# A change to a kernel

A Trainium2 kernel in raw Bass. Each change is traced through the code before it is run; then its result is given, and at the end why.

## The inputs

From the reference program:

~~~python
kernel_name = 'mk_vit_tower_d1_tok_img2048_r4_d8a93a'
~~~

The reference program's inputs, by name, type and shape:

~~~text
x: float32 [64, 64, 64, 2]
L0_tok_A: float32 [64, 64, 64, 2]
L0_tok_B: float32 [64, 64, 2]
L0_tok_log_dt: float32 [64, 1]
L0_attn_Wq: float32 [2048, 512]
L0_attn_Wk: float32 [2048, 512]
L0_attn_Wv: float32 [2048, 512]
L0_attn_Wo: float32 [512, 2048]
L0_ffn_Wg: float32 [512, 8]
L0_ffn_bg: float32 [8]
L0_ffn_Wgate: float32 [6, 512, 256]
L0_ffn_bgate: float32 [6, 256]
L0_ffn_Wup: float32 [6, 512, 256]
L0_ffn_bup: float32 [6, 256]
L0_ffn_Wdown: float32 [6, 256, 512]
L0_ffn_bdown: float32 [6, 512]
L0_ffn_Ws_up: float32 [512, 512]
L0_ffn_bs_up: float32 [512]
L0_ffn_Ws_down: float32 [512, 512]
L0_ffn_bs_down: float32 [512]
~~~

## The kernel

This version passes the check below. Parts that the changes do not touch are left out, as marked.

~~~python
from contextlib import ExitStack
import numpy as np
import concourse.bass as bass
from concourse import mybir
f32 = mybir.dt.float32
f32r = mybir.dt.float32r
ALU = mybir.AluOpType
ACT = mybir.ActivationFunctionType
AX = mybir.AxisListType.X
P = 128
HD, NS, SEQ, CH = 64, 64, 512, 64
QH, GH = 16, 4
NQ, NG = HD // QH, QH // GH
INV = 10
DBL = 8
XC = 2 ** DBL
D, NHEAD, DH = 512, 16, 128
KC = D // P
TOK = CH * HD
HALVES = 2
TH = TOK // HALVES
TG = 512
NTG, TPG = TH // TG, TG // P
NT = TH // P
T = HD
NEXP, TOPK, HID = 8, 6, 256
NSH = 2
HC = HID // P
ITEMS = NHEAD + TOPK + NSH
SCALE = float(DH) ** -0.5
MASKED = -1e30
EPS = 1e-5
WCOLS = 2 * KC * HID + HC * D
ACOLS = 3 * KC * DH + D
SCOLS = KC * HID + HC * D
class Steps:
    def __init__(self, names):
        self.at = {n: i + 1 for i, n in enumerate(names)}
        self.n = len(names)
    def after(self, q, *name):
        return q * self.n + self.at[name]
def ssm_steps():
    G = range(NG)
# ... lines 44 to 68 left out
def ssm_program(nc, ins, hbuf, m, s):
    PE, DV, AC = ssm_steps()
    SR = m["zmat"]
    ET = m["zmat_t"]
    lo, hi = slice(0, 64), slice(64, 128)
    def grp(g):
        return slice(g * GH, (g + 1) * GH)
    def bank_a(g):
        return m["bank"][g][:, :]
    def bank_b(g):
        return m["bank"][NG + g][:, :]
    def a4(g, cols):
        return bank_a(g)[:, 0:GH * cols].rearrange("p (h c) -> p h c", h=GH)
    def b4(g, cols):
        return bank_b(g)[:, 0:GH * cols].rearrange("p (h c) -> p h c", h=GH)
    def heads(q):
        return bass.ds(q * QH, QH)
    def half_dt(q, cols, count=QH, at=0):
        return m["hdt"][:, bass.ds(q * QH + at, count)].unsqueeze(2).to_broadcast([P, count, cols])
    def sync(e, after_first):
        e.dma_start(m["hdt"][:, :], ins["log_dt"].partition_broadcast(P)).then_inc(s["small_in"][0], 16)
        e.dma_start(m["b_all"][:, 0:HD], ins["b"]).then_inc(s["small_in"][1], 16)
        def load(q):
            for k, (dst, src) in enumerate(((m["a_all"], "a"), (m["at_all"], "at"), (m["c_all"], "c"))):
                e.dma_start(dst[:, heads(q), :], ins[src][:, heads(q), :]).then_inc(s["ssm_in"][k], 16)
# ... lines 94 to 113 left out
    def vector(e):
# ... lines 115 to 123 left out
        with e.Fori(0, NQ) as q:
# ... lines 125 to 141 left out
            for g in range(NG):
                e.wait_ge(s["act"], AC.after(q, "G", g))
                v.tensor_reduce(m["rowsum"][:, grp(g)], SR[:, grp(g), 0:128], axis=AX, op=ALU.add,
                                apply_absolute_value=True).then_inc(s["dve"], 1)
            e.wait_ge(s["norm_ready"], q + 1)
            v.reciprocal(m["alpha"][:, :], m["norm"][:, :]).then_inc(s["link"], 1)
            e.wait_ge(s["link"], links * q + 4)
            for g in range(NG):
# ... lines 150 to 153 left out
                v.tensor_tensor(SR[:, grp(g), 0:128], m["ident"][:, :].unsqueeze(1).to_broadcast([P, GH, 128]),
                                SR[:, grp(g), 0:128], ALU.subtract).then_inc(s["dve"], 1)
# ... lines 156 to 171 left out
            def transposed(j, g):
                e.wait_ge(s["pe"], PE.after(q, "T", j, g))
                v.tensor_copy(ET[:, grp(g), :], b4(g, 128)).then_inc(s["dve"], 1)
# ... lines 175 to 198 left out
    def scalar(e, beside_inverse):
        c = nc.scalar
        e.wait_ge(s["small_in"][0], 16)
        c.activation(m["hdt"][:, :], m["hdt"][:, :], ACT.Exp).then_inc(s["link_a"], 1)
        e.wait_ge(s["link_a"], 1)
        c.activation(m["hdt"][:, :], m["hdt"][:, :], ACT.Copy, scale=0.5).then_inc(s["dt_ready"], 1)
        def rotate(z):
            c.activation(z[lo, :, 64:128], z[hi, :, 0:64], ACT.Copy, scale=-1.0)
            return c.activation(z[hi, :, 64:128], z[lo, :, 0:64], ACT.Copy)
        with e.Fori(0, NQ) as q:
            for g in range(NG):
                e.wait_ge(s["dve"], DV.after(q, "B", g))
                rotate(SR[:, grp(g), :]).then_inc(s["act"], 1)
            for g in range(NG):
                e.wait_ge(s["dve"], DV.after(q, "G", g))
                rotate(SR[:, grp(g), :]).then_inc(s["act"], 1)
            beside_inverse(q)
            for k in range(INV - 1):
                for g in range(NG):
                    e.wait_ge(s["dve"], DV.after(q, "S", k, g))
                    rotate(SR[:, grp(g), :]).then_inc(s["act"], 1)
            for g in range(NG):
                e.wait_ge(s["dve"], DV.after(q, "P", g))
                rotate(SR[:, grp(g), :]).then_inc(s["act"], 1)
            for j in range(DBL):
                n = 2 ** j
                for g in range(NG):
                    e.wait_ge(s["dve"], DV.after(q, "K", j, g))
                    rotate(SR[:, grp(g), :]).then_inc(s["act"], 1)
                    if n < 64:
                        c.activation(SR[:, grp(g), 128 + n:128 + 2 * n], a4(g, 128)[:, :, 64:64 + n],
                                     ACT.Copy).then_inc(s["act"], 1)
                    elif n == 64:
                        c.activation(m["xk"][:, grp(g), 0:n], SR[:, grp(g), 128:192], ACT.Copy)
                        c.activation(m["xk"][:, grp(g), n:2 * n], a4(g, 128)[:, :, 64:128], ACT.Copy).then_inc(s["act"], 1)
                    else:
                        c.activation(m["xk"][:, grp(g), n:2 * n], b4(g, n), ACT.Copy).then_inc(s["act"], 1)
            for g in range(NG):
                e.wait_ge(s["pe"], PE.after(q, "Y", g))
                c.activation(m["cy"][:, grp(g), 64:128], a4(g, 128)[:, :, 0:64], ACT.Copy).then_inc(s["act"], 1)
            e.wait_ge(s["outb_free"], q + 1)
            for g in range(NG):
                e.wait_ge(s["pe"], PE.after(q, "F", g))
                c.activation(m["outb"][:, g * GH + 2:g * GH + 4, :],
                             bank_b(g).rearrange("p (h c) -> p h c", h=2), ACT.Copy).then_inc(s["act"], 1)
    def gpsimd(e, beside_inverse):
        with e.Fori(0, NQ) as q:
            e.wait_ge(s["dve"], DV.after(q, "rowsum", NG - 1))
            e.sem_inc(s["turn_pool"], 1)
            nc.gpsimd.partition_all_reduce(m["norm"][:, :], m["rowsum"][:, :], P,
                                           bass.bass_isa.ReduceOp.max).then_inc(s["norm_ready"], 1)
            beside_inverse(q)
    def tensor(e):
        mm = nc.tensor.matmul
        def s_and_third(h):
            return SR[:, h, :].rearrange("p (b c) -> p b c", b=3)[:, 0:3:2, :]
        with e.Fori(0, NQ) as q:
# ... lines 256 to 272 left out
            def transpose(j, g):
                if j == 0:
                    e.wait_ge(s["act"], AC.after(q, "P", g))
                else:
                    e.wait_ge(s["dve"], DV.after(q, "K", j - 1, g))
                    e.wait_ge(s["act"], AC.after(q, "X", j - 1, g))
                for i in range(GH):
                    last = nc.tensor.transpose(b4(g, 128)[:, i, :], SR[:, g * GH + i, 0:128], m["ident"][:, :])
                last.then_inc(s["pe"], 1)
# ... lines 282 to 291 left out
            for j in range(DBL):
                n = 2 ** j
                for g in range(NG):
                    e.wait_ge(s["dve"], DV.after(q, "b", g) if j == 0 else DV.after(q, "T", j, g))
                    for i in range(GH):
                        h = g * GH + i
# ... lines 298 to 307 left out
            for g in range(NG):
                e.wait_ge(s["act"], AC.after(q, "X", DBL - 1, g))
                for i in range(GH):
                    h = g * GH + i
                    last = mm(a4(g, 128)[:, i, :], SR[:, h, 0:128], m["cy"][:, h, :], start=True, stop=True)
                last.then_inc(s["pe"], 1)
            for g in range(NG):
                e.wait_ge(s["act"], AC.after(q, "Y", g))
                for i in range(GH):
                    h = g * GH + i
                    bank = bank_a(g) if i < 2 else bank_b(g)
                    last = mm(bank[:, (i % 2) * XC:(i % 2 + 1) * XC], m["cy"][:, h, :], m["xk"][:, h, :],
                              start=True, stop=True)
                last.then_inc(s["pe"], 1)
    return dict(sync=sync, store=store, vector=vector, scalar=scalar, gpsimd=gpsimd, tensor=tensor)
def token_program(nc, ins, hbuf, wscr, out, m, s):
    HU, VU = NHEAD * NTG, (TOPK + NSH) * NTG
    BQ, BK, BV, BS, BT, BY, BO0, BO1 = (m["bank"][i][:, :] for i in range(8))
    BO = [BO0, BO1, BT, BY]
    BL = [BO0, BO1]
    BR = [BT, BY]
    BG, BU = [BQ, BV], [BK, BS]
    def tile_cols(t):
        return slice(t * P, (t + 1) * P)
    def group_cols(tg):
        return slice(tg * TG, (tg + 1) * TG)
    def pairs(bank):
        return bank.rearrange("p (i c) -> p i c", i=TPG)
    def w_proj(k, which):
        return slice((which * KC + k) * DH, (which * KC + k + 1) * DH)
    W_OUT = slice(3 * KC * DH, ACOLS)
    def w_hid(k, which, j):
        at = (which * KC + k) * HID + j * P
        return slice(at, at + P)
    def w_down(j, shared):
        at = (1 if shared else 2) * KC * HID + j * D
        return slice(at, at + D)
    def three(out_ap, hi, lo, rhi, rlo, start, stop):
        nc.tensor.matmul(out_ap, hi, rhi, start=start, stop=False)
        nc.tensor.matmul(out_ap, hi, rlo, start=False, stop=False)
        return nc.tensor.matmul(out_ap, lo, rhi, start=False, stop=stop)
    def split_hi(dst, src):
        return nc.scalar.activation(dst, src, ACT.Copy)
    def split_lo(dst, src, hi):
        return nc.vector.tensor_tensor(dst, src, hi.bitcast(f32), ALU.subtract)
    def pieces(cols):
        step = -(-cols // 3 // P) * P
        return [(a, min(a + step, cols)) for a in range(0, cols, step)]
    def item_hi(e, n, par, cols, k):
        a, b = pieces(cols)[k]
        e.wait_ge(s["raw_loaded"], 16 * (n + 1))
        e.wait_ge(s["o_done"], 16 * (n - 1) + 1)
        nc.scalar.activation(m["whi"][:, par, a:b], m["raw"][:, a:b], ACT.Copy).then_inc(s["w_hi"], 1)
    def item_lo(e, n, par, cols, bias, between=()):
        for k, (a, b) in enumerate(pieces(cols)):
            e.wait_ge(s["w_hi"], 3 * n + k + 1)
            last = nc.gpsimd.tensor_tensor(m["wlo"][:, par, a:b], m["raw"][:, a:b],
                                           m["whi"][:, par, a:b].bitcast(f32), ALU.subtract)
            if bias and k == 2:
                last = nc.gpsimd.tensor_copy(m["ebias"][:, par, 0:bias], m["raw"][:, cols:cols + bias])
            if k < len(between):
                between[k]()
        last.then_inc(s["w_ready"], 1)
    def norm_group(hf, phase, tg):
        return (hf * 2 + phase) * NTG + tg
    def dve_stats(e, hf, phase, tg):
        v, g = nc.vector, norm_group(hf, phase, tg)
        if phase == 0:
            e.wait_ge(s["acc_loaded"][tg], 16 * (hf + 1))
        else:
            e.wait_ge(s["o_added"], 4 * (hf * (HU + VU) + HU - NTG + tg + 1) + 4)
        for i in range(TPG):
            last = v.bn_stats(m["stats"][:, i, :], m["acc"][:, tg * TPG + i, :])
        last.then_inc(s["ln_stats"], 1)
        e.wait_ge(s["ln_stats"], g + 1)
        e.sem_inc(s["turn_dve"], 1)
        for i in range(TPG):
            last = v.bn_aggr(m["mean_var"][:, i, :], m["stats"][:, i, :])
        last.then_inc(s["ln_aggr"], 1)
    def dve_normalise(e, hf, phase, tg, i):
        g = norm_group(hf, phase, tg)
        if i == 0:
            e.wait_ge(s["ln_rstd"], g + 1)
            e.sem_inc(s["turn_dve"], 1)
        e.wait_ge(s["xn_turned"], g * TPG + i + 1)
        e.sem_inc(s["turn_dve"], 1)
        nc.vector.tensor_scalar(m["xn"][:, i % 2, :], m["acc"][:, tg * TPG + i, :], m["mean_var"][:, i, 0:1],
                                m["rstd"][:, i:i + 1], ALU.subtract, ALU.mult).then_inc(s["xn_ready"], 1)
    def dve_norm(e, hf, phase, tg, i):
        tile = norm_group(hf, phase, tg) * TPG + i
        e.wait_ge(s["x_hi"], tile + 1)
        cols = tile_cols(tg * TPG + i)
        split_lo(m["xlo"][:, :, cols], pairs(BL[i % 2]), m["xhi"][:, :, cols]).then_inc(s["x_split"], 1)
    def dve_norm_alone(e, hf, phase, tg):
        dve_normalise(e, hf, phase, tg, 0)
        if phase == 1:
            dve_gate(e, hf, tg - 1)
        for i in range(TPG):
            if i + 1 < TPG:
                dve_normalise(e, hf, phase, tg, i + 1)
            dve_norm(e, hf, phase, tg, i)
    def dve_gate(e, hf, tg):
        e.wait_ge(s["gate_turned"], hf * NTG + tg + 1)
        nc.vector.tensor_tensor(m["gate"][:, tg * TPG:(tg + 1) * TPG, :],
                                BO1[:, 0:TPG * NEXP].rearrange("p (t x) -> p t x", t=TPG),
                                m["bg"][:, :].unsqueeze(1).to_broadcast([P, TPG, NEXP]), ALU.add).then_inc(s["gate_read"], 1)
    def pool_norm(e, hf, phase, tg):
        p, g = nc.gpsimd, norm_group(hf, phase, tg)
        e.wait_ge(s["ln_aggr"], g + 1)
        e.sem_inc(s["turn_pool"], 1)
        p.tensor_scalar(m["var_eps"][:, :], m["mean_var"][:, :, 1], EPS, None, ALU.add).then_inc(s["ln_eps"], 1)
        e.wait_ge(s["ln_eps"], g + 1)
        p.tensor_tensor(m["rstd"][:, :], m["var_eps"][:, :], m["neg_half"][:, :], ALU.pow).then_inc(s["ln_rstd"], 1)
    def act_norm(e, hf, phase, tg, i):
        e.wait_ge(s["xn_turned"], norm_group(hf, phase, tg) * TPG + i + 3)
        split_hi(m["xhi"][:, :, tile_cols(tg * TPG + i)], pairs(BL[i % 2])).then_inc(s["x_hi"], 1)
    def pe_norm(e, hf, phase, tg, i):
        tile = norm_group(hf, phase, tg) * TPG + i
        e.wait_ge(s["xn_ready"], tile + 1)
        e.wait_ge(s["x_split"], tile + 1)
        for k in range(KC):
            last = nc.tensor.transpose(pairs(BL[i % 2])[:, k, :], m["xn"][:, i % 2, tile_cols(k)], m["ident"][:, :])
        last.then_inc(s["xn_turned"], 1)
    def pe_gate(e, hf, tg):
        e.wait_ge(s["x_split"], (norm_group(hf, 1, tg) + 1) * TPG + 2)
        for k in range(KC):
            last = three(BO0[0:NEXP, :], m["wg_hi"][:, k, :], m["wg_lo"][:, k, :], m["xhi"][:, k, group_cols(tg)],
                         m["xlo"][:, k, group_cols(tg)], k == 0, k == KC - 1)
        last.then_inc(s["gate_done"], 1)
    def act_gate(e, hf, tg):
        e.wait_ge(s["gate_done"], hf * NTG + tg + 1)
        nc.scalar.activation(m["gate_t"][0:NEXP, :], BO0[0:NEXP, :], ACT.Copy).then_inc(s["gate_copied"], 1)
    def pe_turn_gate(e, hf, tg):
        e.wait_ge(s["gate_copied"], hf * NTG + tg + 1)
        e.sem_inc(s["turn_pe"], 1)
        for i in range(TPG):
            last = nc.tensor.transpose(BO1[:, i * NEXP:(i + 1) * NEXP], m["gate_t"][0:NEXP, tile_cols(i)],
                                       m["ident"][0:NEXP, 0:NEXP])
        last.then_inc(s["gate_turned"], 1)
    def norms_beside(step):
        inside = {("start", 0): (0, 1), ("first", 0): (0, 2), ("first", 1): (0, 3)}
        inside.update({("last", 5 + tg): (1, tg) for tg in range(3)})
        after = {("start", 0): (0, 2), ("first", 0): (0, 3)}
        after.update({("last", 4 + tg): (1, tg) for tg in range(NTG)})
        return inside.get(step), after.get(step)
    def pe_project(e, which, bank, free, done, u, n, hf, tg, par):
        if which == 1:
            e.wait_ge(s["w_ready"], n + 1)
            e.wait_ge(s["x_split"], hf * 2 * NT + (tg + 1) * TPG + 2)
        e.wait_ge(free, u + 1)
        for k in range(KC):
            w = w_proj(k, which)
            last = three(bank, m["whi"][:, par, w], m["wlo"][:, par, w], m["xhi"][:, k, group_cols(tg)],
                         m["xlo"][:, k, group_cols(tg)], k == 0, k == KC - 1)
        last.then_inc(done, 1)
    def pe_scores(e, u):
        e.wait_ge(s["q_ready"], u + 2)
        e.wait_ge(s["k_ready"], u + 2)
        e.wait_ge(s["s_read"], u + 1)
        for i in range(TPG):
            c = tile_cols(i)
            last = nc.tensor.matmul(BS[:, c], m["qt"][:, c], m["kt"][:, c], start=True, stop=True)
        last.then_inc(s["s_done"], 1)
    def pe_turn_v(e, u):
        e.wait_ge(s["vt_copied"], u + 1)
        for i in range(TPG):
            last = nc.tensor.transpose(BV[:, tile_cols(i)], m["vt"][:, tile_cols(i)], m["ident"][:, :])
        last.then_inc(s["v_turned"], 1)
    def pe_turn_p(e, u, w):
        e.wait_ge(s["p_ready"], u + 1)
        e.wait_ge(s["o_added"], 4 * w + 3)
        for i in range(TPG):
            last = nc.tensor.transpose(BT[:, tile_cols(i)], m["prob"][:, i, :], m["ident"][:, :])
        last.then_inc(s["p_turned"], 1)
    def pe_mix(e, u, w):
        e.wait_ge(s["pt_ready"], u + 1)
        e.wait_ge(s["v_ready"], u + 2)
        e.wait_ge(s["o_added"], 4 * w + 4)
        for i in range(TPG):
            c = tile_cols(i)
            last = nc.tensor.matmul(BY[:, c], m["v"][:, c], m["pt"][:, c], start=True, stop=True)
        last.then_inc(s["y_done"], 1)
    def pe_out(e, u, w, par):
        e.wait_ge(s["y_split"], u + 1)
        for i in range(TPG):
            e.wait_ge(s["o_added"], 4 * w + i + 1)
            c = tile_cols(i)
            three(BO[i], m["yhi"][:, c], m["ylo"][:, c], m["whi"][:, par, W_OUT], m["wlo"][:, par, W_OUT],
                  True, True).then_inc(s["o_done"], 1)
    def over_heads(hf, step):
        step("start", 0, 0)
        for k in range(2 * NTG):
            step("first", 0, k)
        yield
        for k in range(2 * NTG):
            step("last", NHEAD // 2 - 1, k)
    def pe_attention(e, hf):
        def step(where, pair, k):
            first, last = where == "start", where == "last" and k == 2 * NTG - 1
            beside, _ = norms_beside((where, k))
            at = pair * 2 * NTG + k
            u, w = hf * HU + at, hf * (HU + VU) + at
            par, nxt, npar, ntg = k // NTG, u + 1, (k + 1) // NTG % 2, (k + 1) % NTG
            nn = hf * ITEMS + pair * 2 + (k + 1) // NTG
            if first:
                nxt, npar, ntg, nn = u, 0, 0, hf * ITEMS
            gates = beside[1] - 1 if beside and beside[0] == 1 and beside[1] else None
            if not last:
                pe_project(e, 1, BK, s["k_ready"], s["k_done"], nxt, nn, hf, ntg, npar)
            if not first:
                pe_turn_p(e, u, w)
            if gates is not None:
                pe_gate(e, hf, gates)
            if not last:
                pe_project(e, 0, BQ, s["q_ready"], s["q_done"], nxt, nn, hf, ntg, npar)
            if gates is not None:
                pe_turn_gate(e, hf, gates)
            if not first:
                pe_mix(e, u, w)
            if not last:
                pe_scores(e, nxt)
            if gates is not None:
                e.wait_ge(s["gate_read"], hf * NTG + gates + 1)
            if beside:
                pe_norm(e, hf, *beside, 0)
                pe_norm(e, hf, *beside, 1)
            if not last:
                pe_project(e, 2, BV, s["v_ready"], s["v_done"], nxt, nn, hf, ntg, npar)
            if beside:
                pe_norm(e, hf, *beside, 2)
                pe_norm(e, hf, *beside, 3)
                e.wait_ge(s["x_split"], (norm_group(hf, *beside) + 1) * TPG + 2)
            if not first:
                pe_out(e, u, w, par)
            if not last:
                pe_turn_v(e, nxt)
# ... lines 544 to 550 left out
    def act_attention(e, hf):
        def step(where, pair, k):
            first, last = where == "start", where == "last" and k == 2 * NTG - 1
            beside, _ = norms_beside((where, k))
            u = hf * HU + pair * 2 * NTG + k
            nxt = u if first else u + 1
            gates = beside[1] - 1 if beside and beside[0] == 1 and beside[1] else None
            if not first:
                e.wait_ge(s["p_turned"], u + 1)
                nc.scalar.activation(m["pt"][:, :], BT, ACT.Copy).then_inc(s["pt_ready"], 1)
            if gates is not None:
                act_gate(e, hf, gates)
            if not first and k % NTG < 3:
                cols = WCOLS if where == "last" and k >= NTG else ACOLS
                item_hi(e, hf * ITEMS + pair * 2 + k // NTG + 1, (k // NTG + 1) % 2, cols, k % NTG)
            if not last:
                e.wait_ge(s["q_done"], nxt + 1)
                nc.scalar.activation(m["qt"][:, :], BQ, ACT.Copy).then_inc(s["q_ready"], 1)
            if not first:
                e.wait_ge(s["y_done"], u + 1)
                split_hi(m["yhi"][:, :], BY).then_inc(s["y_hi"], 1)
            if beside:
                act_norm(e, hf, *beside, 0)
                act_norm(e, hf, *beside, 1)
            if not last:
                e.wait_ge(s["row_sub"], nxt + 1)
                nc.scalar.activation(m["sm"][:, :, :], m["sm"][:, :, :], ACT.Exp).then_inc(s["p_exp"], 1)
                e.wait_ge(s["v_done"], nxt + 1)
                nc.scalar.activation(m["vt"][:, :], BV, ACT.Copy).then_inc(s["vt_copied"], 1)
            if beside:
                act_norm(e, hf, *beside, 2)
                act_norm(e, hf, *beside, 3)
        units = over_heads(hf, step)
        next(units)
        with e.Fori(1, NHEAD // 2 - 1) as pair:
            for k in range(2 * NTG):
                step("", pair, k)
        for _ in units:
            pass
    def add_output(e, w, tg, i):
        t = tg * TPG + i
        e.wait_ge(s["o_done"], 4 * w + i + 2)
        nc.vector.tensor_tensor(m["acc"][:, t, :], m["acc"][:, t, :], BO[i], ALU.add).then_inc(s["o_added"], 1)
    def dve_attention(e, hf):
        v = nc.vector
        rows = (slice(0, T), slice(T, P))
        def step(where, pair, k):
            first, last = where == "start", where == "last" and k == 2 * NTG - 1
            beside, after = norms_beside((where, k))
            at = pair * 2 * NTG + k
            u, w = hf * HU + at, hf * (HU + VU) + at
            nxt, tg = (u if first else u + 1), k % NTG
            gates = beside[1] - 1 if beside and beside[0] == 1 and beside[1] else None
            if not last:
                e.wait_ge(s["k_done"], nxt + 1)
                v.tensor_copy(m["kt"][:, :], BK).then_inc(s["k_ready"], 1)
            if beside:
                dve_normalise(e, hf, *beside, 0)
                dve_normalise(e, hf, *beside, 1)
            if gates is not None:
                dve_gate(e, hf, gates)
            if not first:
                e.wait_ge(s["y_hi"], u + 1)
                split_lo(m["ylo"][:, :], BY, m["yhi"][:, :]).then_inc(s["y_split"], 1)
            if not last:
                e.wait_ge(s["s_done"], nxt + 1)
                for r in rows:
                    got = v.scalar_tensor_tensor(m["sm"][r, :, :], pairs(BS)[r, :, r], SCALE,
                                                 m["mask"][r, :].unsqueeze(1).to_broadcast([T, TPG, T]),
                                                 ALU.mult, ALU.add)
                got.then_inc(s["s_read"], 1)
                e.wait_ge(s["s_read"], nxt + 2)
                v.tensor_reduce(m["rmax"][:, :], m["sm"][:, :, :], axis=AX, op=ALU.max).then_inc(s["row_max"], 1)
                e.wait_ge(s["row_max"], nxt + 1)
                v.tensor_tensor(m["sm"][:, :, :], m["sm"][:, :, :], m["rmax"][:, :].unsqueeze(2).to_broadcast([P, TPG, T]),
                                ALU.subtract).then_inc(s["row_sub"], 1)
            if beside:
                dve_norm(e, hf, *beside, 0)
                dve_norm(e, hf, *beside, 1)
                dve_normalise(e, hf, *beside, 2)
                dve_normalise(e, hf, *beside, 3)
            if not last:
                e.wait_ge(s["p_exp"], nxt + 1)
                v.tensor_reduce(m["rsum"][:, :], m["sm"][:, :, :], axis=AX, op=ALU.add).then_inc(s["row_sum"], 1)
                e.wait_ge(s["row_sum"], nxt + 1)
                v.reciprocal(m["rinv"][:, :], m["rsum"][:, :]).then_inc(s["row_inv"], 1)
                e.wait_ge(s["row_inv"], nxt + 1)
                if not first:
                    e.wait_ge(s["p_turned"], u + 1)
                for r in rows:
                    got = v.tensor_tensor(m["prob"][r, :, r], m["sm"][r, :, :],
                                          m["rinv"][r, :].unsqueeze(2).to_broadcast([T, TPG, T]), ALU.mult)
                got.then_inc(s["p_ready"], 1)
            if beside:
                dve_norm(e, hf, *beside, 2)
                dve_norm(e, hf, *beside, 3)
            if not first:
                for i in range(TPG):
                    add_output(e, w, tg, i)
            if not last:
                e.wait_ge(s["v_turned"], nxt + 1)
                v.tensor_copy(m["v"][:, :], BV).then_inc(s["v_ready"], 1)
            if after:
                dve_stats(e, hf, *after)
# ... lines 655 to 663 left out
    RT = NT // 2
    def dve_route(e, hf, part):
        tiles = slice(part * RT, (part + 1) * RT)
        v = nc.vector
        made = [0]
        def link(op):
            made[0] += 1
            op.then_inc(s["route"], 1)
            e.wait_ge(s["route"], (hf * 2 + part) * ROUTE_END + made[0])
        e.wait_ge(s["gate_read"], hf * NTG + 2 * (part + 1))
        gate = m["gate"][:, tiles, :]
        by_e = gate.unsqueeze(3).to_broadcast([P, RT, NEXP, NEXP])
        by_j = gate.unsqueeze(2).to_broadcast([P, RT, NEXP, NEXP])
        link(v.tensor_tensor(m["before"][:, :, :, :], by_j, by_e, ALU.is_gt))
        link(v.tensor_tensor(m["ties"][:, :, :, :], by_j, by_e, ALU.is_equal))
        link(v.tensor_tensor(m["ties"][:, :, :, :], m["ties"][:, :, :, :],
                             m["tri"][:, :, :].unsqueeze(1).to_broadcast([P, RT, NEXP, NEXP]), ALU.mult))
        link(v.tensor_tensor(m["before"][:, :, :, :], m["before"][:, :, :, :], m["ties"][:, :, :, :], ALU.add))
        link(v.tensor_reduce(m["keep"][:, tiles, :], m["before"][:, :, :, :], axis=AX, op=ALU.add))
        link(v.tensor_scalar(m["keep"][:, tiles, :], m["keep"][:, tiles, :], TOPK - 0.5, None, ALU.is_lt))
        link(v.tensor_reduce(m["gmax"][:, tiles], gate, axis=AX, op=ALU.max))
        link(v.tensor_tensor(gate, gate, m["gmax"][:, tiles].unsqueeze(2).to_broadcast([P, RT, NEXP]), ALU.subtract))
        e.wait_ge(s["gate_exp"], hf * 2 + part + 1)
        link(v.tensor_tensor(gate, gate, m["keep"][:, tiles, :], ALU.mult))
        link(v.tensor_reduce(m["gmax"][:, tiles], gate, axis=AX, op=ALU.add))
        link(v.reciprocal(m["gmax"][:, tiles], m["gmax"][:, tiles]))
        link(v.tensor_tensor(m["w8"][:, tiles, 0:TOPK], gate[:, :, 0:TOPK],
                             m["gmax"][:, tiles].unsqueeze(2).to_broadcast([P, RT, TOPK]), ALU.mult))
        link(v.tensor_copy(m["w8hi"][:, tiles, :], m["w8"][:, tiles, :]))
        e.wait_ge(s["w_turned"], hf * NTG + 2 * part + 1)
        link(v.tensor_copy(m["ws"][:, :, 0:NEXP], m["w8hi"][:, tiles, :].bitcast(f32)))
        link(v.tensor_tensor(m["ws"][:, :, 32:32 + NEXP], m["w8"][:, tiles, :], m["w8hi"][:, tiles, :].bitcast(f32), ALU.subtract))
        link(v.tensor_copy(m["ws"][:, :, 64:64 + NEXP], m["w8hi"][:, tiles, :].bitcast(f32)))
        link(v.tensor_copy(m["ws"][:, :, 96:96 + NEXP], m["w8"][:, tiles, :]))
        assert made[0] == ROUTE_END
    ROUTE_SUB, ROUTE_END = 8, 17
    def act_gate_exp(e, hf, part):
        tiles = slice(part * RT, (part + 1) * RT)
        e.wait_ge(s["route"], (hf * 2 + part) * ROUTE_END + ROUTE_SUB)
        nc.scalar.activation(m["gate"][:, tiles, :], m["gate"][:, tiles, :], ACT.Exp).then_inc(s["gate_exp"], 1)
    def act_weights(e, hf, tg):
        e.wait_ge(s["w_turned"], hf * NTG + tg + 2)
        if tg >= 2:
            e.wait_ge(s["w_out"][tg - 2], 16 * (hf + 1))
        nc.scalar.activation(m["w3t"][:, group_cols(tg)], BR[tg % 2], ACT.Copy)
        nc.scalar.activation(m["w8t"][96:128, tg % 2, :], BR[tg % 2][96:128, :], ACT.Copy).then_inc(s["wt_ready"], 1)
    def pe_turn_weights(e, hf, part):
        e.wait_ge(s["route"], (hf * 2 + part + 1) * ROUTE_END)
        for tg in (2 * part, 2 * part + 1):
            if part:
                e.wait_ge(s["wt_ready"], hf * NTG + tg - 1)
            else:
                e.sem_inc(s["turn_pe"], 1)
            for i in range(TPG):
                last = nc.tensor.transpose(BR[tg % 2][:, tile_cols(i)], m["ws"][:, (tg % 2) * TPG + i, :], m["ident"][:, :])
            last.then_inc(s["w_turned"], 1)
    def pe_hidden(e, v, r, n, hf, tg, par, shared, chunks=range(HC)):
        e.wait_ge(s["w_ready"], n + 1)
        e.wait_ge(s["x_split"], hf * 2 * NT + NT + (tg + 1) * TPG + 2)
        for j in chunks:
            for which, bank, done in ((0, BG[j], s["g_done"]), (1, BU[j], s["u_done"])):
                if which and shared:
                    continue
                if which:
                    e.wait_ge(s["u_used"], 2 * r + j + 1)
                else:
                    e.wait_ge(s["g_used"], 2 * v + j + 1)
                for k in range(KC):
                    c = w_hid(k, which, j)
                    last = three(bank, m["whi"][:, par, c], m["wlo"][:, par, c], m["xhi"][:, k, group_cols(tg)],
                                 m["xlo"][:, k, group_cols(tg)], k == 0, k == KC - 1)
                last.then_inc(done, 1)
    def pe_down(e, v, w, k8, par, shared, bias=False):
        slot = k8 % 2
        e.wait_ge(s["hid_split"], 2 * v + 4)
        for i in range(TPG):
            e.wait_ge(s["o_added"], 4 * w + i + 1)
            c = tile_cols(i)
            if bias:
                nc.tensor.matmul(BO[i], m["w3t"][:, tile_cols(k8 % NTG * TPG + i)], m["bd3"][:, :], start=True, stop=False)
            for j in range(HC):
                d = w_down(j, shared)
                last = three(BO[i], m["hhi"][:, slot, j, c], m["hlo"][:, slot, j, c], m["whi"][:, par, d],
                             m["wlo"][:, par, d], j == 0 and not bias, j == HC - 1)
            last.then_inc(s["o_done"], 1)
    def pe_first_norm(e, hf, w):
        e.wait_ge(s["o_added"], 4 * w + 2)
        e.sem_inc(s["turn_pe"], 1)
        for i in range(TPG):
            pe_norm(e, hf, 0, 0, i)
        e.wait_ge(s["x_split"], (norm_group(hf, 0, 0) + 1) * TPG + 2)
        e.sem_inc(s["turn_pe"], 1)
    def act_first_norm(e, hf):
        for i in range(TPG):
            act_norm(e, hf, 0, 0, i)
    def pe_experts(e, hf):
        v0, w0, r0, n0 = hf * VU, hf * (HU + VU) + HU, hf * TOPK * NTG, hf * ITEMS + NHEAD
        def step(at, item, k, shared, next_shared, last=False):
            if not last:
                pe_hidden(e, v0 + at + 1, r0 + at + 1, n0 + item + (1 if k % NTG == NTG - 1 else 0), hf,
                          (k + 1) % NTG, (k + 1) // NTG % 2, next_shared)
            else:
                pe_first_norm(e, hf + 1, w0 + at)
            pe_down(e, v0 + at, w0 + at, k, k // NTG, shared, bias=shared and k >= NTG)
        with e.Fori(0, 2) as pair:
            for k in range(8):
                step(pair * 8 + k, pair * 2 + k // NTG, k, False, False)
        for k in range(8):
            step(16 + k, 4 + k // NTG, k, False, k == 7)
        for k in range(8):
            step(24 + k, 6 + k // NTG, k, True, True, last=k == 7)
    def act_experts(e, hf):
        v0, r0, n0 = hf * VU, hf * TOPK * NTG, hf * ITEMS + NHEAD
        def hidden(at, k, shared):
            silu(at, k)
            split(at, k, shared)
        def silu(at, k):
            par, v = k // NTG, v0 + at
            for j in range(HC):
                e.wait_ge(s["g_done"], 2 * v + j + 1)
                e.wait_ge(s["hid_split"], 2 * v + j + 1)
                nc.scalar.activation(m["sg"][:, j, :], BG[j], ACT.Silu,
                                     bias=m["ebias"][:, par, j:j + 1]).then_inc(s["g_used"], 1)
        def split(at, k, shared):
            slot, v, r = k % 2, v0 + at, r0 + at
            for j in range(HC):
                if shared:
                    e.wait_ge(s["g_used"], 2 * v + j + 3)
                else:
                    e.wait_ge(s["hd_ready"], 2 * r + j + 5)
                split_hi(m["hhi"][:, slot, j, :], m["sg"][:, j, :]).then_inc(s["hid_hi"], 1)
        def step(at, item, k, next_shared, cols, last=False):
            if not last:
                hidden(at + 1, (k + 1) % 8, next_shared)
            else:
                act_first_norm(e, hf + 1)
            if k % NTG < 3:
                item_hi(e, n0 + item + 1, (k // NTG + 1) % 2, cols, k % NTG)
        silu(0, 0)
        for tg in (2, 3):
            act_weights(e, hf, tg)
        split(0, 0, False)
        with e.Fori(0, 2) as pair:
            for k in range(8):
                step(pair * 8 + k, pair * 2 + k // NTG, k, False, WCOLS)
        for k in range(8):
            step(16 + k, 4 + k // NTG, k, k == 7, WCOLS if k < NTG else SCOLS)
        for k in range(8):
            step(24 + k, 6 + k // NTG, k, True, SCOLS if k < NTG else ACOLS, last=k == 7)
    def dve_experts(e, hf):
        vec = nc.vector
        v0, w0, r0 = hf * VU, hf * (HU + VU) + HU, hf * TOPK * NTG
        def hidden(at, half_at, k, shared):
            par, slot = k // NTG, k % 2
            v, r = v0 + at, r0 + at
            for j in range(HC if not shared else 0):
                e.wait_ge(s["g_used"], 2 * v + j + 3)
                e.wait_ge(s["u_done"], 2 * r + j + 1)
                vec.scalar_tensor_tensor(m["sg"][:, j, :], BU[j], m["ebias"][:, par, HC + j:HC + j + 1],
                                         m["sg"][:, j, :], ALU.add, ALU.mult).then_inc(s["u_used"], 1)
                e.wait_ge(s["u_used"], 2 * r + j + 3)
                e.wait_ge(s["wb_loaded"][slot], 16 * (hf * (TOPK * NTG // 2) + half_at + 1))
                vec.tensor_tensor(m["sg"][:, j, :], m["sg"][:, j, :], m["wb"][:, slot, :], ALU.mult).then_inc(s["hd_ready"], 1)
            for j in range(HC):
                e.wait_ge(s["hid_hi"], 2 * v + j + 1)
                split_lo(m["hlo"][:, slot, j, :], m["sg"][:, j, :], m["hhi"][:, slot, j, :]).then_inc(s["hid_split"], 1)
        def step(at, half_next, k, next_shared, before_last=False, last=False):
            if not last:
                hidden(at + 1, half_next, (k + 1) % 8, next_shared)
            else:
                dve_norm_alone(e, hf + 1, 0, 0)
            if before_last:
                dve_stats(e, hf + 1, 0, 0)
            for i in range(TPG):
                add_output(e, w0 + at, k % NTG, i)
        hidden(0, 0, 0, False)
        with e.Fori(0, 2) as pair:
            for k in range(8):
                step(pair * 8 + k, pair * 4 + (k + 1) // 2, k, False)
        for k in range(8):
            step(16 + k, 8 + (k + 1) // 2, k, k == 7)
        for k in range(8):
            step(24 + k, None, k, True, before_last=k == 6, last=k == 7)
    def load_item(e, n, src, cols):
        e.wait_ge(s["w_ready"], n)
        e.dma_start(m["raw"][:, 0:cols], src).then_inc(s["raw_loaded"], 16)
    def load_acc(e, half, tg):
        t0 = half * NT + tg * TPG
        e.dma_start(m["acc"][:, tg * TPG:(tg + 1) * TPG, :],
                    tokens(hbuf)[:, t0:t0 + TPG, :]).then_inc(s["acc_loaded"][tg], 16)
    def tokens(dram):
        return dram.rearrange("c h l -> (c h) l").rearrange("(t p) l -> p t l", p=P)
    def sync(e):
        for half in range(HALVES):
            n0 = half * ITEMS
            if half == 0:
                for tg in range(NTG):
# ... lines 861 to 869 left out
            def weights_back(ex, tg):
                r = (half * TOPK + ex) * NTG + tg
                e.wait_ge(s["hd_ready"], 2 * r + 2)
                e.dma_start(m["wb"][:, tg % 2, :],
                            wscr[half, bass.ds(ex, 1), group_cols(tg)].squeeze(0).partition_broadcast(P))\
                 .then_inc(s["wb_loaded"][tg % 2], 16)
# ... lines 876 to 884 left out
            def store_group(tg):
                w = half * (HU + VU) + HU + VU - NTG + tg
                e.wait_ge(s["o_added"], 4 * (w + 1) + 4)
                e.dma_start(tokens(out)[:, half * NT + tg * TPG:half * NT + (tg + 1) * TPG, :],
                            m["acc"][:, tg * TPG:(tg + 1) * TPG, :]).then_inc(s["out_stored"][tg], 16)
            def next_group(tg):
                e.wait_ge(s["out_stored"][tg], 16 * (half + 1))
                if half + 1 < HALVES or tg == 0:
                    load_acc(e, (half + 1) % HALVES, tg)
# ... lines 894 to 897 left out
            next_group(NTG - 1)
        e.wait_ge(s["raw_loaded"], 16 * (HALVES * ITEMS + 1))
        e.wait_ge(s["acc_loaded"][0], 16 * (HALVES + 1))
    def vector(e):
        dve_stats(e, 0, 0, 0)
        dve_norm_alone(e, 0, 0, 0)
        with e.Fori(0, HALVES) as hf:
            dve_stats(e, hf, 0, 1)
            dve_attention(e, hf)
            dve_route(e, hf, 0)
            dve_norm_alone(e, hf, 1, NTG - 1)
            dve_gate(e, hf, NTG - 1)
            dve_route(e, hf, 1)
            dve_experts(e, hf)
    def scalar(e):
        act_first_norm(e, 0)
        with e.Fori(0, HALVES) as hf:
            act_attention(e, hf)
            act_gate(e, hf, NTG - 2)
            act_gate_exp(e, hf, 0)
            for i in range(TPG):
                act_norm(e, hf, 1, NTG - 1, i)
            act_gate(e, hf, NTG - 1)
            for tg in (0, 1):
                act_weights(e, hf, tg)
            act_gate_exp(e, hf, 1)
            act_experts(e, hf)
    def tensor(e):
        for i in range(TPG):
            pe_norm(e, 0, 0, 0, i)
        with e.Fori(0, HALVES) as hf:
            pe_attention(e, hf)
            first = hf * VU, hf * TOPK * NTG, hf * ITEMS + NHEAD, hf, 0, 0, False
            e.wait_ge(s["o_added"], 4 * (hf * (HU + VU) + HU) + 2)
            pe_gate(e, hf, NTG - 2)
            pe_hidden(e, *first, chunks=[0])
# ... lines 934 to 943 left out
            e.sem_inc(s["turn_pe"], 1)
            pe_experts(e, hf)
    def gpsimd(e):
        pool_norm(e, 0, 0, 0)
        with e.Fori(0, HALVES) as hf:
# ... lines 949 to 953 left out
            with e.Fori(1, NHEAD // 2 - 1) as pair:
                for k in range(2):
                    item_lo(e, n0 + pair * 2 + k + 1, (k + 1) % 2, ACOLS, 0)
            item_lo(e, n0 + NHEAD - 1, 1, ACOLS, 0)
            item_lo(e, n0 + NHEAD, 0, WCOLS, 2 * HC,
                    between=[lambda tg=tg: pool_norm(e, hf, 1, tg) for tg in range(2)])
            pool_norm(e, hf, 1, 2)
            pool_norm(e, hf, 1, 3)
            with e.Fori(0, 2) as pair:
                for k in range(2):
                    item_lo(e, n0 + NHEAD + pair * 2 + k + 1, (k + 1) % 2, WCOLS, 2 * HC)
            item_lo(e, n0 + NHEAD + TOPK - 1, 1, WCOLS, 2 * HC)
            for k in range(2):
                item_lo(e, n0 + NHEAD + TOPK + k, k, SCOLS, HC)
            item_lo(e, n0 + ITEMS, 0, ACOLS, 0)
            pool_norm(e, hf + 1, 0, 0)
    def first_item_hi(e, q):
        e.wait_ge(s["raw_loaded"], 16)
        part = bass.ds(q * (ACOLS // NQ), ACOLS // NQ)
        nc.scalar.activation(m["whi"][:, 0, part], m["raw"][:, part], ACT.Copy).then_inc(s["first_hi"], 1)
    def first_item_lo(e, q):
        part = bass.ds(q * (ACOLS // NQ), ACOLS // NQ)
        e.wait_ge(s["first_hi"], q + 1)
        nc.gpsimd.tensor_tensor(m["wlo"][:, 0, part], m["raw"][:, part], m["whi"][:, 0, part].bitcast(f32),
                                ALU.subtract).then_inc(s["first_lo"], 1)
    return dict(sync=sync, vector=vector, scalar=scalar, tensor=tensor, gpsimd=gpsimd,
                first_item_hi=first_item_hi, first_item_lo=first_item_lo)
def program(nc, ins, out):
    hbuf = nc.dram_tensor("hidden_rows", [CH, HD, SEQ], f32, kind="Internal").ap()
    wscr = nc.dram_tensor("routed_weights", [HALVES, NEXP, TH], f32, kind="Internal").ap()
    buffers, sems = {}, {}
    with ExitStack() as ctx:
        buffers.update({n: ctx.enter_context(nc.sbuf_tensor(n, shape, dt)) for n, shape, dt in (
# ... lines 987 to 997 left out
        at = nc.sbuf_base
        size = 4 * (3 * NT * D + 10 * 1024)
        ctx.enter_context(nc.sbuf_tensor("arena", [P, size // 4], f32))
        def lay(offset, tensors):
            for n, shape, dt in tensors:
                buffers[n] = nc.alloc_sbuf_tensor_at(n, [P] + shape, dt, offset=at + offset)
                offset += -(-4 * int(np.prod(shape)) // 32) * 32
            assert offset <= size
            return offset
# ... lines 1007 to 1019 left out
        buffers["bank"] = [ctx.enter_context(nc.psum_tensor(f"bank{i}", [P, 512], f32)) for i in range(8)]
        sems.update({n: ctx.enter_context(nc.semaphore(n)) for n in (
# ... lines 1022 to 1030 left out
        for n, k in (("small_in", 2), ("ssm_in", 3), ("rows_out", 2 * NG), ("acc_loaded", NTG), ("out_stored", NTG),
                     ("w_out", NTG), ("wb_loaded", 2), ("bd_part", 3)):
            sems[n] = [ctx.enter_context(nc.semaphore(f"{n}{i}")) for i in range(k)]
# ... lines 1034 to 1038 left out
        def _(e):
            ssm["sync"](e, lambda: e.dma_start(m["raw"][:, 0:ACOLS], ins["wattn"][0]).then_inc(s["raw_loaded"], 16))
            e.dma_start(m["wg_raw"][:, :, :], ins["wg"]).then_inc(s["wg_loaded"], 16)
            e.dma_start(m["bg"][:, :], ins["bg"].partition_broadcast(P)).then_inc(s["bg_loaded"], 16)
            e.wait_ge(s["zeroed"], 4)
            for k in range(3):
                e.dma_start(m["xn"][32 * k:32 * k + TOPK + 1, 0, :], ins["bdown"]).then_inc(s["bd_part"][k], 16)
            e.sem_inc(s["outb_free"], 1)
            ssm["store"](e)
            tok["sync"](e)
        @block.gpsimd
        def _(e):
            p = nc.gpsimd
            p.memset(m["ident"][:, :], 0.0).then_inc(s["zeroed"], 1)
            p.memset(m["mask"][:, :], 0.0).then_inc(s["zeroed"], 1)
            p.memset(m["tri"][:, :, :], 1.0).then_inc(s["zeroed"], 1)
            p.memset(m["xn"][:, 0, :], 0.0).then_inc(s["zeroed"], 1)
            p.memset(m["w8"][:, :, :], 0.0).then_inc(s["zeroed"], 1)
            e.wait_ge(s["zeroed"], 5)
# ... lines 1058 to 1089 left out
        def _(e):
            e.sem_inc(s["g_used"], 2)
            e.sem_inc(s["q_ready"], 1)
            e.sem_inc(s["w_hi"], 3)
            ssm["scalar"](e, lambda q: tok["first_item_hi"](e, q))
            e.wait_ge(s["wg_loaded"], 16)
            nc.scalar.activation(m["wg_hi"][:, :, :], m["wg_raw"][:, :, :], ACT.Copy).then_inc(s["bd_hi"], 1)
            for k in range(3):
                e.wait_ge(s["bd_part"][k], 16)
            nc.scalar.activation(m["bd3"][0:64, :], m["xn"][0:64, 0, :], ACT.Copy)
            nc.scalar.activation(m["bd_tmp"][64:128, :], m["xn"][64:128, 0, :], ACT.Copy).then_inc(s["bd_hi"], 1)
            tok["scalar"](e)
        @block.tensor
        def _(e):
            e.sem_inc(s["o_done"], 1)
            e.sem_inc(s["xn_turned"], 2)
            e.sem_inc(s["w_turned"], 1)
            e.wait_ge(s["ident_ready"], 1)
            ssm["tensor"](e)
            e.wait_ge(s["router_ready"], 1)
            tok["tensor"](e)
    return nc
def kernel(x, L0_tok_A, L0_tok_B, L0_tok_log_dt, L0_attn_Wq, L0_attn_Wk, L0_attn_Wv, L0_attn_Wo, L0_ffn_Wg,
# ... lines 1113 to 1116 left out
    def proj(w):
        return np.asarray(w).reshape(NHEAD, DH, KC, P).transpose(0, 3, 2, 1).reshape(NHEAD, P, KC * DH)
    def up(w):
        return np.asarray(w).reshape(-1, KC, P, HID).transpose(0, 2, 1, 3).reshape(-1, P, KC * HID)
    def down(w):
        return np.asarray(w).reshape(-1, HC, P, D).transpose(0, 2, 1, 3).reshape(-1, P, HC * D)
    def bias(b):
        return np.asarray(b).reshape(-1, HC, P).transpose(0, 2, 1)
# ... lines 1125 to 1143 left out
    ins = {n: nc.dram_tensor(f"in_{n}", v.shape, mybir.dt.from_np(v.dtype), kind="ExternalInput").ap()
           for n, v in arrays.items()}
    out = nc.dram_tensor("out", [CH, HD, D], f32, kind="ExternalOutput").ap()
# ... lines 1147 to 1150 left out
~~~

## The check

Each version is built for the chip and then run in the instruction-level simulator with its race detector on. The run must end, and the outputs must be finite and agree with the reference within bounds. A version can fail by a data race, a semaphore race, a deadlock, NaN or inf, wrong values, a read of memory that it has not written, or a refusal by the build. The simulator fills memory that was never written with NaN and refuses most reads of bytes that still belong to an earlier tile. The race detector takes semaphore waits and drains, with what follows from them, as order. Queue order serves between TensorE's matmuls and transposes, except in the row-tile case below; on another engine it does not order a compute instruction's write after an earlier compute instruction's read, whatever the distance. It also counts as data races, when nothing orders them, two engines on one PSUM bank and 32-partition quadrant, reads included; two matmuls from different row tiles of one tiling mode into one bank and quadrant; and two Pool instructions in which different Q7 cores both read or both write the same 16 partitions, the cores being counted from each operand's start partition. A wait on an engine's compute instruction covers its earlier compute instructions. Most reads of SBUF or PSUM bytes last written under another tensor's name are refused, padding included.

## Change 1, to the kernel above

~~~diff
--- before.py
+++ after.py
@@ -324,7 +324,6 @@
     HU, VU = NHEAD * NTG, (TOPK + NSH) * NTG
     BQ, BK, BV, BS, BT, BY, BO0, BO1 = (m["bank"][i][:, :] for i in range(8))
     BO = [BO0, BO1, BT, BY]
-    BL = [BO0, BO1]
     BR = [BT, BY]
     BG, BU = [BQ, BV], [BK, BS]
     def tile_cols(t):
@@ -370,6 +369,8 @@
         last.then_inc(s["w_ready"], 1)
     def norm_group(hf, phase, tg):
         return (hf * 2 + phase) * NTG + tg
+    def norm_bank(phase, tg, i):
+        return (BU if (phase, tg) == (0, 0) else [BO0, BO1])[i % 2]
     def dve_stats(e, hf, phase, tg):
         v, g = nc.vector, norm_group(hf, phase, tg)
         if phase == 0:
@@ -397,7 +398,7 @@
         tile = norm_group(hf, phase, tg) * TPG + i
         e.wait_ge(s["x_hi"], tile + 1)
         cols = tile_cols(tg * TPG + i)
-        split_lo(m["xlo"][:, :, cols], pairs(BL[i % 2]), m["xhi"][:, :, cols]).then_inc(s["x_split"], 1)
+        split_lo(m["xlo"][:, :, cols], pairs(norm_bank(phase, tg, i)), m["xhi"][:, :, cols]).then_inc(s["x_split"], 1)
     def dve_norm_alone(e, hf, phase, tg):
         dve_normalise(e, hf, phase, tg, 0)
         if phase == 1:
@@ -420,13 +421,13 @@
         p.tensor_tensor(m["rstd"][:, :], m["var_eps"][:, :], m["neg_half"][:, :], ALU.pow).then_inc(s["ln_rstd"], 1)
     def act_norm(e, hf, phase, tg, i):
         e.wait_ge(s["xn_turned"], norm_group(hf, phase, tg) * TPG + i + 3)
-        split_hi(m["xhi"][:, :, tile_cols(tg * TPG + i)], pairs(BL[i % 2])).then_inc(s["x_hi"], 1)
+        split_hi(m["xhi"][:, :, tile_cols(tg * TPG + i)], pairs(norm_bank(phase, tg, i))).then_inc(s["x_hi"], 1)
     def pe_norm(e, hf, phase, tg, i):
         tile = norm_group(hf, phase, tg) * TPG + i
         e.wait_ge(s["xn_ready"], tile + 1)
         e.wait_ge(s["x_split"], tile + 1)
         for k in range(KC):
-            last = nc.tensor.transpose(pairs(BL[i % 2])[:, k, :], m["xn"][:, i % 2, tile_cols(k)], m["ident"][:, :])
+            last = nc.tensor.transpose(pairs(norm_bank(phase, tg, i))[:, k, :], m["xn"][:, i % 2, tile_cols(k)], m["ident"][:, :])
         last.then_inc(s["xn_turned"], 1)
     def pe_gate(e, hf, tg):
         e.wait_ge(s["x_split"], (norm_group(hf, 1, tg) + 1) * TPG + 2)
@@ -746,32 +747,26 @@
                 last = three(BO[i], m["hhi"][:, slot, j, c], m["hlo"][:, slot, j, c], m["whi"][:, par, d],
                              m["wlo"][:, par, d], j == 0 and not bias, j == HC - 1)
             last.then_inc(s["o_done"], 1)
-    def pe_first_norm(e, hf, w):
-        e.wait_ge(s["o_added"], 4 * w + 2)
-        e.sem_inc(s["turn_pe"], 1)
-        for i in range(TPG):
-            pe_norm(e, hf, 0, 0, i)
-        e.wait_ge(s["x_split"], (norm_group(hf, 0, 0) + 1) * TPG + 2)
-        e.sem_inc(s["turn_pe"], 1)
-    def act_first_norm(e, hf):
-        for i in range(TPG):
-            act_norm(e, hf, 0, 0, i)
     def pe_experts(e, hf):
         v0, w0, r0, n0 = hf * VU, hf * (HU + VU) + HU, hf * TOPK * NTG, hf * ITEMS + NHEAD
-        def step(at, item, k, shared, next_shared, last=False):
+        def step(at, item, k, shared, next_shared, norm=False, last=False):
             if not last:
                 pe_hidden(e, v0 + at + 1, r0 + at + 1, n0 + item + (1 if k % NTG == NTG - 1 else 0), hf,
                           (k + 1) % NTG, (k + 1) // NTG % 2, next_shared)
-            else:
-                pe_first_norm(e, hf + 1, w0 + at)
+            if norm:
+                pe_norm(e, hf + 1, 0, 0, 0)
+                pe_norm(e, hf + 1, 0, 0, 1)
             pe_down(e, v0 + at, w0 + at, k, k // NTG, shared, bias=shared and k >= NTG)
+            if norm:
+                pe_norm(e, hf + 1, 0, 0, 2)
+                pe_norm(e, hf + 1, 0, 0, 3)
         with e.Fori(0, 2) as pair:
             for k in range(8):
                 step(pair * 8 + k, pair * 2 + k // NTG, k, False, False)
         for k in range(8):
             step(16 + k, 4 + k // NTG, k, False, k == 7)
         for k in range(8):
-            step(24 + k, 6 + k // NTG, k, True, True, last=k == 7)
+            step(24 + k, 6 + k // NTG, k, True, True, norm=k == 6, last=k == 7)
     def act_experts(e, hf):
         v0, r0, n0 = hf * VU, hf * TOPK * NTG, hf * ITEMS + NHEAD
         def hidden(at, k, shared):
@@ -792,11 +787,12 @@
                 else:
                     e.wait_ge(s["hd_ready"], 2 * r + j + 5)
                 split_hi(m["hhi"][:, slot, j, :], m["sg"][:, j, :]).then_inc(s["hid_hi"], 1)
-        def step(at, item, k, next_shared, cols, last=False):
+        def step(at, item, k, next_shared, cols, norm=False, last=False):
             if not last:
                 hidden(at + 1, (k + 1) % 8, next_shared)
-            else:
-                act_first_norm(e, hf + 1)
+            if norm:
+                for i in range(TPG):
+                    act_norm(e, hf + 1, 0, 0, i)
             if k % NTG < 3:
                 item_hi(e, n0 + item + 1, (k // NTG + 1) % 2, cols, k % NTG)
         silu(0, 0)
@@ -809,7 +805,7 @@
         for k in range(8):
             step(16 + k, 4 + k // NTG, k, k == 7, WCOLS if k < NTG else SCOLS)
         for k in range(8):
-            step(24 + k, 6 + k // NTG, k, True, SCOLS if k < NTG else ACOLS, last=k == 7)
+            step(24 + k, 6 + k // NTG, k, True, SCOLS if k < NTG else ACOLS, norm=k == 6, last=k == 7)
     def dve_experts(e, hf):
         vec = nc.vector
         v0, w0, r0 = hf * VU, hf * (HU + VU) + HU, hf * TOPK * NTG
@@ -827,15 +823,22 @@
             for j in range(HC):
                 e.wait_ge(s["hid_hi"], 2 * v + j + 1)
                 split_lo(m["hlo"][:, slot, j, :], m["sg"][:, j, :], m["hhi"][:, slot, j, :]).then_inc(s["hid_split"], 1)
-        def step(at, half_next, k, next_shared, before_last=False, last=False):
+        def step(at, half_next, k, next_shared, stats=False, norm=False, last=False):
             if not last:
                 hidden(at + 1, half_next, (k + 1) % 8, next_shared)
-            else:
-                dve_norm_alone(e, hf + 1, 0, 0)
-            if before_last:
-                dve_stats(e, hf + 1, 0, 0)
+            if norm:
+                for i in range(2):
+                    dve_normalise(e, hf + 1, 0, 0, i)
+                for i in range(2):
+                    dve_norm(e, hf + 1, 0, 0, i)
+                    dve_normalise(e, hf + 1, 0, 0, i + 2)
             for i in range(TPG):
                 add_output(e, w0 + at, k % NTG, i)
+            if norm:
+                for i in range(2, 4):
+                    dve_norm(e, hf + 1, 0, 0, i)
+            if stats:
+                dve_stats(e, hf + 1, 0, 0)
         hidden(0, 0, 0, False)
         with e.Fori(0, 2) as pair:
             for k in range(8):
@@ -843,7 +846,7 @@
         for k in range(8):
             step(16 + k, 8 + (k + 1) // 2, k, k == 7)
         for k in range(8):
-            step(24 + k, None, k, True, before_last=k == 6, last=k == 7)
+            step(24 + k, None, k, True, stats=k == 5, norm=k == 6, last=k == 7)
     def load_item(e, n, src, cols):
         e.wait_ge(s["w_ready"], n)
         e.dma_start(m["raw"][:, 0:cols], src).then_inc(s["raw_loaded"], 16)
@@ -910,7 +913,8 @@
             dve_route(e, hf, 1)
             dve_experts(e, hf)
     def scalar(e):
-        act_first_norm(e, 0)
+        for i in range(TPG):
+            act_norm(e, 0, 0, 0, i)
         with e.Fori(0, HALVES) as hf:
             act_attention(e, hf)
             act_gate(e, hf, NTG - 2)
~~~

### Trace

1. The diff, in order.
- `BL` is removed.
- `norm_bank(phase, tg, i)` is added. Group (0,0) uses `BU` = banks 1 and 3, and the other groups keep `BO0`/`BO1` = banks 6 and 7.
- `dve_norm`, `act_norm` and `pe_norm` use `norm_bank`.
- `pe_first_norm` (waits on `o_added` and `x_split`, two `turn_pe` increments) and `act_first_norm` are removed.
- `pe_experts`: the next half's group-0 norm moves from step k=7 to k=6, two tiles before `pe_down` and two after.
- `act_experts`: four `act_norm` calls at k=6, between `hidden` and `item_hi`.
- `dve_experts`: stats move to the end of k=5, and the normalise/split work moves to k=6 around `add_output`.
- `scalar`: the old helper is inlined for the initial norm.

2. Constants: TH=2048, NT=16, NTG=4, TPG=4, ITEMS=24, HU=64, VU=32. The norm of (hf+1,0,0) for hf=0 has g=(1*2+0)*4=8, so its tiles are 32..35.

3. All three users of the bank must agree. `pe_norm` writes, `act_norm` reads and `dve_norm` reads `norm_bank(phase, tg, i)` with the same arguments, so tiles 0 and 2 use bank 1 and tiles 1 and 3 use bank 3. Each shape is `pairs(bank)`, [128,4,128], as before. `BL` has no remaining printed use.

4. Initial norm: can banks 1 and 3 still be read by the SSM part? They are `bank_a(1)` and `bank_a(3)`. The printed scalar code reads `bank_a` for Y, and the tensor's last loop waits `AC.after(q, "Y", g)` before it writes F. The scalar's F copy reads only `bank_b`. The evacuation of `bank_a` after F is in left-out lines of `vector`. If it runs on the Vector engine, `e.wait_ge(s["xn_ready"], tile + 1)` covers it, because that increment comes from a later Vector instruction. The printed lines give no sign of another reader.

5. After the initial norm, who writes bank 1 next? It is `pe_project(e, 1, BK, ...)`, which waits `x_split >= hf*32 + 4 + 2`: 6 for hf=0 and 38 for hf=1. With the starting credit of 2 implied by `x_split >= tile + 1`, that means all four splits of tiles 0..3, or of 32..35. Each split follows `x_hi`, so the scalar reads are covered as well. Bank 3 is next written by `pe_scores`, later on the tensor queue. This is ordered.

6. Late norm: are banks 1 and 3 free at step k=6 (at=30)? Shared items skip `which`=1, so the last `BU` write is for at=23, and its Vector read precedes the `xn_ready` increment on the Vector queue. `xhi` columns 0..511 were last read by `pe_hidden` for at=28, issued in step k=3 before `pe_norm`. `act_norm` waits on `xn_turned`, which covers that. No race shows here.

7. The removed waits: `o_added >= 4w+2` and the trailing `x_split` protected banks 6 and 7. This norm no longer touches those banks. The next norm in them is (hf,0,1) in the start step. Its `xn_ready` comes from a Vector instruction behind the at=31 `add_output` calls, so it is covered.

8. Stats at k=5: `dve_stats` waits `acc_loaded[0] >= 16*(hf+2)`. The load follows the store of group 0, whose adds belong to at=28 (k=4). The driving lines of `sync` are partly left out. Even an order that places `store_group(1)` first needs only the adds of at=29, and those are issued before the new stats in step 5. The printed lines show no wait against this placement.

9. Next, the chain that produces `rstd`. `dve_normalise(..., i=0)` waits `ln_rstd >= g+1` = 9. Only `pool_norm(e, hf + 1, 0, 0)` gives that increment. In `gpsimd`, unchanged and printed:
`item_lo(e, n0 + ITEMS, 0, ACOLS, 0)`
`pool_norm(e, hf + 1, 0, 0)`
So the Pool first runs the whole of `item_lo` for n=24 (hf=0), with no `between` entries.

10. What does that `item_lo` need? ACOLS = 3*4*128+512 = 2048. `pieces`: -2048//3 = -683, -683//128 = -6, step 768, giving (0,768), (768,1536), (1536,2048). It waits `w_hi` >= 3*24+1, +2 and +3, that is 73, 74 and 75. The scalar program starts `w_hi` at 3 for item 0, and each `item_hi` piece adds 1. The value 75 therefore needs piece k=2 of item 24.

11. Where is that piece issued? In `act_experts`, `item_hi(e, n0 + item + 1, ..., k % NTG)` with n0=16 and item=6+k//4. For k=4,5,6 the item is 7, n=24, and the pieces are 0, 1, 2. Piece 2 thus belongs to step k=6. In the old code step 6 had no norm, so 75 was reached, and step 7 did the norm. Now step 6 issues, in order, `hidden(31)`, `act_norm` for i=0..3, and then `item_hi` piece 2.

12. Does the scalar queue reach piece 2 without the norm? `act_norm` i=0 waits `xn_turned >= 32+0+3` = 35. The credit is 2 and tiles 0..31 give 34, so tile 32 must be transposed first. `pe_norm` for tile 32 waits `xn_ready >= 33`, which comes from `dve_normalise` i=0 of group 8. That waits `ln_rstd >= 9`.

13. Closing the chain:
- scalar, at `act_norm` i=0, waits for the tensor's tile 32;
- tensor, at `pe_norm` i=0, waits for Vector's `xn_ready` 33;
- Vector, at `dve_normalise` i=0, waits for Pool's `ln_rstd` 9;
- Pool, at `item_lo` for n=24, piece 2, waits for `w_hi` 75;
- scalar issues the increment to 75 only after `act_norm`.

Could any other increment lift `w_hi`? The only sources are the initial 3 and `item_hi`, one per piece, and the count to 74 uses all of them. ScalarE's queue is strict FIFO by the Trainium skill's PSUM page, and a wait on its stream holds everything behind it. No schedule escapes.

14. Could the remaining order in step 6 break separately? Vector does normalise 0, 1, split 0, normalise 2, split 1, normalise 3, then the adds of at=30, then splits 2 and 3. The tensor does tiles 0 and 1, `pe_down`, then tiles 2 and 3. Taken without the Pool, this would progress: normalise 2 needs only tile 0's transpose, and `pe_down` needs splits from step 5. The fault lies only in the Pool/scalar link.

15. Weighing: the bank moves and removed waits close on `xn_ready` and `x_split`. The four-engine cycle at the end of the first half is certain and is met before any output of later groups. The forecast is a run that stops with scalar, tensor, Vector and Pool waiting on each other.

Verdict before the run: it deadlocks (chance of passing: 3 in 100).

### Result

The version deadlocked.

~~~text
DeadlockException: Deadlock detected!
simulate(): machine quiescent with 7 timeline(s) still parked — deadlock:
  Core 0: ACT waits for PE, PE waits for DVE, DVE waits for PL, PL waits for ACT.
  The program has branches, so an instruction said to be still to come may never run.
  Core 0: ACT is stuck at I-6406 (Activation, kernel.py:349): xn_turned (Sem132) is 34 and must be >= 35. PE I-7683 (Matmult, kernel.py:430) adds 1 on each pass of its loop, and PE is stuck in that loop at I-12954; 31 more instructions would add to it.
  Core 0: PE is stuck at I-12954 (EventSemaphore, just before kernel.py:430): xn_ready (Sem131) is 32 and must be >= 33. DVE I-1597 (TensorScalarPtr, kernel.py:395) adds 1 on each pass of its loop, and DVE is stuck in that loop at I-4460; 31 more instructions would add to it.
  Core 0: DVE is stuck at I-4460 (EventSemaphore, just before kernel.py:395): ln_rstd (Sem130) is 8 and must be >= 9. PL I-564 (TensorTensor, kernel.py:421) adds 1 on each pass of its loop, and PL is stuck in that loop at I-832; 7 more instructions would add to it.
  Core 0: PL is stuck at I-832 (TensorTensor, kernel.py:363): w_hi (Sem125) is 74 and must be >= 75. ACT I-5102 (Activation, kernel.py:359) adds 1 on each pass of its loop, and ACT is stuck in that loop at I-6406; 35 more instructions would add to it.
  Core 0: SP is stuck at I-356 (DMACopy, kernel.py:891): o_added (Sem165) is 380 and must be >= 384. DVE I-1712 (TensorTensor, kernel.py:594) adds 1 on each pass of its loop, and DVE is stuck in that loop at I-4460; 191 more instructions would add to it.
~~~

## Trying a fix

Steps 9 to 13 found this cycle: ACT at `xn_turned` 34 of 35, PE at `xn_ready` 32 of 33, DVE at `ln_rstd` 8 of 9, PL at `w_hi` 74 of 75. Piece 2 of item 24 must precede `act_norm` on ScalarE; swapping the two blocks suffices.

~~~diff
--- before.py
+++ after.py
@@ -791,9 +791,9 @@
             if not last:
                 hidden(at + 1, (k + 1) % 8, next_shared)
+            if k % NTG < 3:
+                item_hi(e, n0 + item + 1, (k // NTG + 1) % 2, cols, k % NTG)
             if norm:
                 for i in range(TPG):
                     act_norm(e, hf + 1, 0, 0, i)
-            if k % NTG < 3:
-                item_hi(e, n0 + item + 1, (k // NTG + 1) % 2, cols, k % NTG)
         silu(0, 0)
         for tg in (2, 3):
~~~

The moved piece waits for `o_done` 369, which the outputs up to at=27 supply, and for `raw_loaded` 400, already met by piece 0. `w_hi` then reaches 75 and Pool can give `ln_rstd` 9. Every count keeps its total. Tile 34 needs `pe_down` of at=30, whose `o_added` bound of 380 is met. The remaining risk is a race in banks 1, 3, 6 or 7 that the stop hid; the waits on `xn_ready` and `x_split` appear to cover it. Chance of passing: 88 in 100.

The patched version passed the check.

The run confirms that the cycle is gone, with no race, wrong value or second stop; the patched version was not run on a chip. The patch cures the fault and keeps the norm in step 6, but `act_norm` now queues behind piece 2. The cause's "must precede `act_norm`" holds only for Pool's printed order: `item_lo` could instead call `pool_norm` through `between`, after piece 1.

## Why change 1 failed

The deciding rule lies in the code: each engine meets its waits in program order, so an increment placed behind a wait cannot help to satisfy that wait. In the passing kernel the norm stood in step 7, after piece 2 of step 6, so Pool could finish `item_lo` first. A chip would hang too, since the Trainium skill's page on debugging hangs names unsatisfiable semaphore waits as a cause of a hang; that was not run.

The trace in hindsight. Steps 9 to 13 decided it, and they hold. The counts 32 and 8, which the trace left unsaid, are in the message. Step 4 rested on left-out `vector` lines for the evacuation of `bank_a`, and step 8 on left-out `sync` lines. The message supports step 8: VectorE stands at `dve_normalise`, past the moved stats. `o_added` 380 is the credit of 4 plus 4*94, so the adds of at=29 are done. The pass of the patched version leaves the moved banks and removed waits of steps 5 to 7 without a complaint from the checker.

To carry over. When work is moved to an earlier step on some engines, trace the unmoved engine that feeds it, and check that nothing ahead of that feed waits for an increment now issued behind the moved work.
